# A change to a kernel

A Trainium2 kernel in Tile for eight cores. Each change is traced through the code before it is run; then its result is given, and at the end why.

## The inputs

From the reference program:

~~~python
kernel_name = 'mk_prb_d1_jaxref_r2_f980ef'
~~~

The reference program's inputs, by name, type and shape, before any split over the cores:

~~~text
L0_attn_x: bfloat16 [4, 2048, 512]
L0_attn_W_in: bfloat16 [2048, 512]
L0_attn_conv_w: bfloat16 [1024, 1, 4]
L0_attn_conv_b: bfloat16 [1024]
L0_attn_W_B: bfloat16 [64, 1024]
L0_attn_W_C: bfloat16 [1024, 64]
L0_attn_D_param: bfloat16 [1024]
L0_attn_W_out: bfloat16 [512, 1024]
L0_attn_ln_gamma: bfloat16 [512]
L0_attn_ln_beta: bfloat16 [512]
L0_ffn_gate_w: bfloat16 [8, 512]
L0_ffn_ln_gamma: bfloat16 [512]
L0_ffn_ln_beta: bfloat16 [512]
L0_ffn_fc1s: bfloat16 [8, 2048, 512]
L0_ffn_b1s: bfloat16 [8, 2048]
L0_ffn_fc2s: bfloat16 [8, 512, 2048]
L0_ffn_b2s: bfloat16 [8, 512]
~~~

## The kernel

This version passes the check below.

~~~python
import numpy as np
import ml_dtypes
import concourse.bass as bass
import concourse.tile as tile
from concourse.libnrt import PhysicalAddress, get_dma_mask_from_physical, logical_to_physical_core_id
from concourse import mybir
F32 = mybir.dt.float32
BF16 = mybir.dt.bfloat16
I32 = mybir.dt.int32
U32 = mybir.dt.uint32
ALU = mybir.AluOpType
ACTF = mybir.ActivationFunctionType
AXES = ("core_a", "core_b", "hbm")
GROUP = [list(range(8))]
def input_shard_spec():
    return {
        "L0_ffn_fc1s": (AXES, None, None),
        "L0_ffn_b1s": (AXES, None),
        "L0_ffn_fc2s": (AXES, None, None),
        "L0_ffn_b2s": (AXES, None),
    }
def kernel(tc, ins, outs):
    nc = tc.nc
    x = ins["L0_attn_x"]
    xf = x[:, :, :].flatten_outer_dims()
    out = outs[0][:, :, :].flatten_outer_dims()
    W_in, W_out = ins["L0_attn_W_in"], ins["L0_attn_W_out"]
    W_B, W_C = ins["L0_attn_W_B"], ins["L0_attn_W_C"]
    pid = nc.partition_id()
    P = 128
    pp = np.arange(P)
    tab = {}
    cols = []
    def add(name, a):
        tab[name] = (sum(c.shape[1] for c in cols), a.shape[1])
        cols.append(a.astype(np.float32))
    add("ones", np.ones((P, P)))
    add("tri", (pp[:, None] < pp[None, :]) * 1.0)
    add("ident", np.eye(P))
    add("G", ((pp[:, None] // 8) == np.arange(16)[None, :]) * 1.0)
    NPASS = 7
    add("kstep", np.stack([(pp // 8 + 1) * 16.0 ** -(i + 1) for i in range(NPASS)], 1))
    add("p64", pp[:, None] * 64)
    add("ip1", pp[:, None] + 1 + 128 * np.arange(8)[None, :])
    add("ccol", np.tile(np.arange(64)[None, :], (P, 1)))
    add("mhalf", np.full((P, 8), -0.5))
    cst_np = np.concatenate(cols, 1)
    cst_d = nc.inline_tensor(cst_np, name="cst_tab")
    iota_d = nc.inline_tensor(np.arange(1024, dtype=np.float32)[None, :], name="iota_tab")
    idb_d = nc.inline_tensor(np.eye(P).astype(ml_dtypes.bfloat16), name="idb_tab")
    dec_d = nc.inline_tensor(
        np.tile((0.95 ** np.arange(1, 1025, dtype=np.float64))[None, :], (64, 1)).astype(np.float32), name="dec_tab")
    odd_d = nc.inline_tensor(
        np.tile((np.arange(8) % 2)[:, None], (1, P)).astype(np.float32), name="odd_tab")
    v_all = nc.dram_tensor("v_all", [8192], F32)
    h_all = nc.dram_tensor("h_all", [8, 64], F32)
    CW = (128,) * 4
    CO = (0, 128, 256, 384)
    dense = [nc.dram_tensor(f"dense{i}", [8192, w], BF16) for i, w in enumerate(CW)]
    from contextlib import ExitStack
    with ExitStack() as ctx:
        cp = ctx.enter_context(tc.sbuf_pool(name="const", bufs=1))
        wp = ctx.enter_context(tc.sbuf_pool(name="work", bufs=2))
        ps_t = ctx.enter_context(tc.psum_pool(name="ps_t", bufs=2))
        ps_m = ctx.enter_context(tc.psum_pool(name="ps_m", bufs=4))
        ps_s = ctx.enter_context(tc.psum_pool(name="ps_s", bufs=2))
        warm = cp.tile([1, 2], F32, name="warm")
        nc.vector.memset(warm[:], 0.0)
        nc.scalar.activation(out=warm[:], in_=warm[:], func=ACTF.Silu)
        xo = cp.tile([P, 8, 512], BF16, name="xo")
        xsrc = xf[bass.ds(pid * 1024, 1024), :].rearrange("(p j) d -> p j d", p=P)
        idb = cp.tile([P, P], BF16, name="idb")
        nc.sync.dma_start(out=idb[:], in_=idb_d[:, :])
        wwk = cp.tile([P, 2048], BF16, name="wwk", tag="m4")
        win = wwk[:, 0:1024].rearrange("p (t d) -> p t d", t=2)
        nc.sync.dma_start(out=win, in_=W_in[bass.ds(pid * 256, 256), :].rearrange("(t p) d -> p t d", p=P))
        gw = cp.tile([8, 512], BF16, name="gw")
        nc.sync.dma_start(out=gw[:], in_=ins["L0_ffn_gate_w"][:, :])
        for h in range(2):
            nc.sync.dma_start(out=xo[:, h * 4:h * 4 + 4, :], in_=xsrc[:, h * 4:h * 4 + 4, :])
        cst = cp.tile([P, cst_np.shape[1]], F32, name="cst")
        nc.sync.dma_start(out=cst[:], in_=cst_d[:, :])
        def C(name):
            a, n = tab[name]
            return cst[:, a:a + n]
        halo = cp.tile([3, 512], BF16, name="halo")
        nc.sync.dma_start(out=halo[:], in_=xf[bass.ds((pid // 2) * 2048 + 1021, 3), :])
        odd = cp.tile([P, 1], F32, name="odd")
        nc.sync.dma_start(out=odd[:], in_=odd_d[bass.ds(pid, 1), :].rearrange("a p -> p a"))
        wO = cp.tile([P, 4, P], BF16, name="wO")
        nc.sync.dma_start(out=wO[:], in_=W_out[:, bass.ds(pid * 128, 128)].rearrange("(t p) c -> p t c", p=P))
        prm = cp.tile([40, P], BF16, name="prm")
        nc.sync.dma_start(out=prm[0:8, :], in_=ins["L0_attn_conv_b"][:].rearrange("(a p) -> a p", p=P))
        nc.sync.dma_start(out=prm[8:16, :], in_=ins["L0_attn_D_param"][:].rearrange("(a p) -> a p", p=P))
        nc.sync.dma_start(out=prm[16:32, :], in_=ins["L0_ffn_b1s"][:, :].rearrange("o (a p) -> (o a) p", p=P))
        nc.sync.dma_start(out=prm[32:36, :], in_=ins["L0_ffn_ln_gamma"][:].rearrange("(a p) -> a p", p=P))
        nc.sync.dma_start(out=prm[36:40, :], in_=ins["L0_ffn_ln_beta"][:].rearrange("(a p) -> a p", p=P))
        cwr = cp.tile([8, P, 4], BF16, name="cwr")
        nc.sync.dma_start(out=cwr[:], in_=ins["L0_attn_conv_w"][:, :, :].rearrange("(a p) o k -> a p (o k)", p=P))
        b2r = cp.tile([P, 512], BF16, name="b2r")
        nc.gpsimd.memset(b2r[:], 0.0)
        nc.sync.dma_start(out=b2r[0:1, :], in_=ins["L0_ffn_b2s"][:, :])
        bcw = cp.tile([P, 4096], BF16, name="bcw", tag="cl3")
        wB = bcw[0:64, 0:1024]
        nc.sync.dma_start(out=wB, in_=W_B[:, :])
        wC = bcw[:, 1024:1536].rearrange("p (t s) -> p t s", s=64)
        nc.sync.dma_start(out=wC, in_=W_C[:, :].rearrange("(t p) s -> p t s", p=P))
        lgb = cp.tile([P, 2, 512], BF16, name="lgb")
        nc.sync.dma_start(out=lgb[:, 0, :], in_=ins["L0_attn_ln_gamma"][:].partition_broadcast(P))
        nc.sync.dma_start(out=lgb[:, 1, :], in_=ins["L0_attn_ln_beta"][:].partition_broadcast(P))
        zero = cp.tile([P, 512], BF16, name="zero")
        nc.gpsimd.memset(zero[:], 0.0)
        onesb = cp.tile([P, P], BF16, name="onesb")
        nc.gpsimd.memset(onesb[:], 0.0)
        nc.gpsimd.memset(onesb[0:1, :], 1.0)
        nc.gpsimd.memset(bcw[64:128, 2048:4096], 0.0)
        eps = cp.tile([P, 1], F32, name="eps")
        nc.gpsimd.memset(eps[:], 1e-5)
        c95 = cp.tile([64, 1], F32, name="c95")
        nc.gpsimd.memset(c95[:], 0.95)
        iota = cp.tile([P, 1024], F32, name="iota")
        nc.sync.dma_start(out=iota[:], in_=iota_d[0, :].partition_broadcast(P))
        winb = wwk[:, 1024:2048].rearrange("p (k e) -> p k e", k=4)
        pt = ps_t.tile([P, 4, 2, P], BF16, tag="pt", name="pt")
        for dt in range(4):
            for t in range(2):
                nc.tensor.transpose(pt[:, dt, t, :], win[:, t, dt * 128:(dt + 1) * 128], idb[:])
        nc.scalar.copy(out=winb, in_=pt[:].rearrange("p k t q -> p k (t q)"))
        wot = cp.tile([P, 512], BF16, name="wot")
        pt = ps_t.tile([P, 4, P], BF16, tag="pt", name="pt")
        for t in range(4):
            nc.tensor.transpose(pt[:, t, :], wO[:, t, :], idb[:])
        nc.scalar.copy(out=wot[:], in_=pt[:].rearrange("p t q -> p (t q)"))
        winT = cp.tile([P, 8, 4, 256], BF16, name="winT", tag="big0")
        with tc.collective(replica_groups=GROUP, shared_outs=[winT[:]], sems=1, stream="w") as cc:
            (recv,) = cc.sems
            inc = cc.remote_dma_broadcast_einops(winT[:], winb, remote_sem=recv, repeat="R p k e -> S p R k e")
            wsend = cc.last_trigger
            cc.wait_inc(recv, inc, acquire=[winT[:]])
        def rstd_of(var_ap, shape, tag):
            r = wp.tile(shape, F32, tag=tag, name=tag)
            nc.vector.tensor_scalar(out=r[:], in0=var_ap, scalar1=1e-5, scalar2=None, op0=ALU.add)
            nc.gpsimd.tensor_tensor(out=r[:], in0=r[:], in1=cst[0:shape[0], tab["mhalf"][0]:tab["mhalf"][0] + shape[1]], op=ALU.pow)
            return r
        with tc.high_priority():
            st = cp.tile([P, 8, 6], F32, name="st")
            mv = cp.tile([P, 8, 2], F32, name="mv")
            for j in range(8):
                nc.vector.bn_stats(out=st[:, j, :], in_=xo[:, j, :])
            for j in range(8):
                nc.vector.bn_aggr(out=mv[:, j, :], in_=st[:, j, :])
            with tc.issue_after(wsend.ins):
                rstd = rstd_of(mv[:, :, 1], [P, 8], "rstd")
            sth = cp.tile([3, 6], F32, name="sth")
            mvh = cp.tile([3, 2], F32, name="mvh")
            nc.vector.bn_stats(out=sth[:], in_=halo[:])
            nc.vector.bn_aggr(out=mvh[:], in_=sth[:])
            with tc.issue_after(wsend.ins):
                rh = rstd_of(mvh[:, 1:2], [3, 1], "rh")
            gT = cp.tile([P, 4, 9], BF16, name="gT")
            nc.vector.memset(gT[:, :, 8:9], 1.0)
            pt = ps_t.tile([P, 4, 8], BF16, tag="pt", name="pt")
            for dt in range(4):
                nc.tensor.transpose(pt[:, dt, :], gw[:, dt * 128:(dt + 1) * 128], idb[0:8, 0:8])
            nc.scalar.copy(out=gT[:, :, 0:8], in_=pt[:])
            gsum = cp.tile([P, 8], F32, name="gsum")
            pg = ps_s.tile([P, 8], F32, tag="ps", name="pg")
            onesbb = cp.tile([P, P], BF16, name="onesbb")
            nc.vector.memset(onesbb[:], 1.0)
            for dt in range(4):
                nc.tensor.matmul(pg[:], lhsT=onesbb[:], rhs=gT[:, dt, 0:8], start=dt == 0, stop=dt == 3)
            nc.scalar.copy(out=gsum[:], in_=pg[:])
            xT = cp.tile([P, 4, 1024], BF16, name="xT", tag="x0")
            for dt in range(4):
                pt = ps_t.tile([P, 8, P], BF16, tag="pt", name="pt")
                for j in range(8):
                    nc.tensor.transpose(pt[:, j, :], xo[:, j, dt * 128:(dt + 1) * 128], idb[:])
                eng = nc.scalar.copy
                eng(out=xT[:, dt, :], in_=pt[:].rearrange("p j q -> p (j q)"))
            psc = ps_s.tile([P, 8, 8], F32, tag="ps", name="psc")
            for j in range(8):
                for dt in range(4):
                    nc.tensor.matmul(psc[:, j, :], lhsT=xT[:, dt, j * 128:(j + 1) * 128], rhs=gT[:, dt, 0:8],
                                     start=dt == 0, stop=dt == 3)
            sc = cp.tile([P, 8, 8], F32, name="sc")
            tmp = cp.tile([P, 8, 8], F32, name="tmp")
            nc.vector.tensor_tensor(out=tmp[:], in0=mv[:, :, 0:1].to_broadcast([P, 8, 8]),
                                    in1=gsum[:].unsqueeze(1).to_broadcast([P, 8, 8]), op=ALU.mult)
            nc.vector.tensor_tensor(out=sc[:], in0=psc[:], in1=tmp[:], op=ALU.subtract)
            nc.vector.tensor_tensor(out=sc[:], in0=sc[:], in1=rstd[:].unsqueeze(2).to_broadcast([P, 8, 8]), op=ALU.mult)
            nc.scalar.activation(out=sc[:], in_=sc[:], func=ACTF.Tanh)
            nc.vector.tensor_scalar(out=sc[:], in0=sc[:], scalar1=1.0, scalar2=0.5, op0=ALU.add, op1=ALU.mult)
            vT = cp.tile([8, 1024], F32, name="vT", tag="t4a")
            for h in range(2):
                pv = ps_s.tile([8, 4, P], F32, tag="ps", name="pv")
                for j in range(4):
                    lpv = nc.tensor.transpose(pv[:, j, :], sc[:, h * 4 + j, :], C("ident"))
                nc.vector.tensor_copy(out=vT[:].rearrange("e (q j) -> e j q", j=8)[:, h * 4:(h + 1) * 4, :], in_=pv[:])
            with tc.collective(replica_groups=GROUP, shared_outs=[v_all[:]], sems=1, stream="v") as cc:
                (recv,) = cc.sems
                inc = cc.remote_dma_broadcast_einops(v_all[:], vT[:], remote_sem=recv, rearrange="R S t -> S (R t)")
                vsend = cc.last_trigger
                cc.wait_inc(recv, inc, acquire=[v_all[:]])
        T = cp.tile([P, 129], F32, name="T")
        vA = T[:, 64:128]
        vB = cp.tile([P, 1024], F32, name="vB", tag="t4b")
        with tc.high_priority():
            nc.vector.tensor_copy(out=T[:, 128:129], in_=C("p64"))
            vld = nc.sync.dma_start(out=vB[:], in_=v_all[:].rearrange("(q t) -> q t", q=8).unsqueeze(0).to_broadcast([16, 8, 1024]))
            vld = nc.sync.dma_start(out=vA, in_=v_all[:].rearrange("(p c) -> p c", p=P))
        f2 = cp.tile([P, 4, 2048], BF16, name="f2", tag="nat0")
        def clear(i):
            dmas = []
            w = CW[i]
            for q in range(4):
                dmas.append(nc.sync.dma_start(
                    out=dense[i][q * 2048:(q + 1) * 2048, :].rearrange("(p r) c -> p (r c)", p=P).rearrange("p (a b) -> p a b", b=512),
                    in_=zero[:].unsqueeze(1).to_broadcast([P, w // 32, 512])))
            return dmas
        f1 = cp.tile([P, 16, 512], BF16, name="f1", tag="nat1")
        with tc.issue_after(vld.ins):
            nc.sync.dma_start(out=f1[:], in_=ins["L0_ffn_fc1s"][0].rearrange("(t p) d -> p t d", p=P))
            nc.sync.dma_start(out=f2[:], in_=ins["L0_ffn_fc2s"][0].rearrange("(t p) f -> p t f", p=P))
            lz = (clear(0) + clear(1))[-1]
        xn = cp.tile([P, 8, 512], BF16, name="xn", tag="xn")
        base = xo
        for j in range(8):
            nc.vector.tensor_scalar(out=xn[:, j, :], in0=xo[:, j, :], scalar1=mv[:, j, 0:1], scalar2=rstd[:, j:j + 1],
                                    op0=ALU.subtract, op1=ALU.mult)
        with tc.issue_after(vsend.ins):
            for j in range(8):
                nc.gpsimd.tensor_tensor(out=base[:, j, :], in0=xn[:, j, :], in1=xo[:, j, :], op=ALU.add)
                nc.gpsimd.tensor_tensor(out=base[:, j, :], in0=base[:, j, :], in1=lgb[:, 1, :], op=ALU.add)
        nc.vector.tensor_scalar(out=rh[:], in0=rh[:], scalar1=odd[0:3, :], scalar2=None, op0=ALU.mult)
        xh = cp.tile([3, 512], BF16, name="xh")
        nc.vector.tensor_scalar(out=xh[:], in0=halo[:], scalar1=mvh[:, 0:1], scalar2=rh[:], op0=ALU.subtract, op1=ALU.mult)
        xnT = cp.tile([P, 4, 1024], BF16, name="xnT", tag="x1")
        xhT = cp.tile([P, 4, 3], BF16, name="xhT")
        with tc.issue_after(lpv.ins):
            for dt in range(4):
                pt = ps_t.tile([P, 8, P], BF16, tag="pt", name="pt")
                for j in range(8):
                    nc.tensor.transpose(pt[:, j, :], xn[:, j, dt * 128:(dt + 1) * 128], idb[:])
                (nc.vector.tensor_copy if dt % 2 else nc.scalar.copy)(out=xnT[:, dt, :].rearrange("p (q j) -> p j q", j=8), in_=pt[:])
            pt = ps_t.tile([P, 4, 4], BF16, tag="pt", name="pt")
            for dt in range(4):
                nc.tensor.transpose(pt[:, dt, 0:3], xh[:, dt * 128:(dt + 1) * 128], idb[0:3, 0:3])
            nc.scalar.copy(out=xhT[:], in_=pt[:, :, 0:3])
        pp_ = cp.tile([P, 40], F32, name="pp")
        pt = ps_t.tile([P, 40], BF16, tag="pt", name="pt")
        nc.tensor.transpose(pt[:], prm[:], idb[0:40, 0:40])
        nc.scalar.copy(out=pp_[:], in_=pt[:])
        cb, Dp, b1, ga, be = pp_[:, 0:8], pp_[:, 8:16], pp_[:, 16:32], pp_[:, 32:36], pp_[:, 36:40]
        cw = cp.tile([P, 4, 8], F32, name="cw")
        pt = ps_t.tile([P, 4, 8], BF16, tag="pt", name="pt")
        for k in range(4):
            nc.tensor.transpose(pt[:, k, :], cwr[:, :, k], idb[0:8, 0:8])
        nc.scalar.copy(out=cw[:], in_=pt[:])
        def transpose_rows(dst, src, t0, n_inner, nt, engs):
            for k in range(n_inner):
                pt = ps_t.tile([P, nt, P], BF16, tag="pt", name="pt")
                for t in range(nt):
                    nc.tensor.transpose(pt[:, t, :], src[:, t0 + t, k * 128:(k + 1) * 128], idb[:])
                eng = engs[k % len(engs)]
                eng(out=dst[:, k, t0 * 128:(t0 + nt) * 128], in_=pt[:].rearrange("p t q -> p (t q)"))
        ACP, VCP = nc.scalar.copy, nc.vector.tensor_copy
        def win_t(row, dt):
            return winT[:, row // 256, dt, row % 256:row % 256 + 128]
        sg = cp.tile([P, 8, 1024], BF16, name="sg", tag="sg")
        xi = cp.tile([P, 8, 1028], BF16, name="xi", tag="xi")
        def project(row, c):
            pm = ps_m.tile([P, 512], F32, tag="pm", name="pm")
            for dt in range(4):
                pmm[0] = nc.tensor.matmul(pm[:], lhsT=win_t(row, dt), rhs=xnT[:, dt, c * 512:(c + 1) * 512], start=dt == 0, stop=dt == 3)
            return pm
        def unit(n):
            et, c = n % 16 // 2, n % 2
            pm = project((0 if n < 16 else 1024) + et * 128, c)
            if n < 16:
                nc.scalar.copy(out=xi[:, et, 4 + c * 512:4 + (c + 1) * 512], in_=pm[:])
            else:
                nc.scalar.activation(out=sg[:, et, c * 512:(c + 1) * 512], in_=pm[:], func=ACTF.Silu)
        last = [lpv]
        todo = iter(range(32))
        def units(k):
            with tc.issue_after(last[0].ins):
                for n in [n for _, n in zip(range(k), todo)]:
                    unit(n)
            last[0] = pmm[0]
        pmm = [None]
        ph = ps_s.tile([P, 8, 4], F32, tag="ps", name="ph")
        for et in range(8):
            for dt in range(4):
                nc.tensor.matmul(ph[:, et, 0:3], lhsT=win_t(et * 128, dt), rhs=xhT[:, dt, :], start=dt == 0, stop=dt == 3)
        nc.scalar.copy(out=xi[:, :, 1:4], in_=ph[:, :, 0:3])
        units(4)
        with tc.high_priority():
            lo = cp.tile([P, 1], F32, name="lo")
            nc.vector.memset(lo[:], 0.0)
            for i in range(NPASS):
                thr = wp.tile([P, 1], F32, name="thr")
                nc.vector.tensor_tensor(out=thr[:], in0=lo[:], in1=C("kstep")[:, i:i + 1], op=ALU.add)
                junk = wp.tile([P, 1024], BF16, name="junk", tag="t2", bufs=4)
                cnt = wp.tile([P, 1], F32, name="cnt")
                nc.vector.tensor_scalar(out=junk[:], in0=vB[:], scalar1=thr[:], scalar2=None, op0=ALU.is_ge, op1=ALU.add,
                                        accum_out=cnt[:])
                gc = wp.tile([P, 16], F32, name="gc")
                nc.vector.tensor_scalar(out=gc[:], in0=C("G"), scalar1=cnt[:], scalar2=None, op0=ALU.mult)
                pc = ps_s.tile([P, 16], F32, tag="ps", name="pc")
                with tc.issue_after(last[0].ins):
                    last[0] = nc.tensor.matmul(pc[:], lhsT=C("ones"), rhs=gc[:], start=True, stop=True)
                units(2)
                jk = wp.tile([P, 16], F32, name="jk")
                jj = wp.tile([P, 1], F32, name="jj")
                nc.vector.tensor_scalar(out=jk[:], in0=pc[:], scalar1=1023.5, scalar2=None, op0=ALU.is_ge, op1=ALU.add,
                                        accum_out=jj[:])
                nc.vector.scalar_tensor_tensor(out=lo[:], in0=jj[:], scalar=float(16.0 ** -(i + 1)), in1=lo[:],
                                               op0=ALU.mult, op1=ALU.add)
            gt = cp.tile([P, 64], F32, name="gt")
            eq = cp.tile([P, 64], F32, name="eq")
            c2 = cp.tile([P, 2], F32, name="c2")
            nc.vector.tensor_scalar(out=gt[:], in0=vA, scalar1=lo[:], scalar2=None, op0=ALU.is_gt, op1=ALU.add,
                                    accum_out=c2[:, 0:1])
            nc.vector.tensor_scalar(out=eq[:], in0=vA, scalar1=lo[:], scalar2=None, op0=ALU.is_equal, op1=ALU.add,
                                    accum_out=c2[:, 1:2])
            po = ps_s.tile([P, 1], F32, tag="ps", name="po")
            with tc.issue_after(last[0].ins):
                nc.tensor.matmul(po[:], lhsT=C("ones"), rhs=c2[:, 0:1], start=True, stop=False)
                last[0] = nc.tensor.matmul(po[:], lhsT=C("tri"), rhs=c2[:, 1:2], start=False, stop=True)
            units(1)
            one64 = C("ones")[:, 0:64]
            eqs = cp.tile([P, 64], F32, name="eqs")
            nc.vector.tensor_tensor_scan(out=eqs[:], data0=one64, data1=eq[:], initial=0.0, op0=ALU.mult, op1=ALU.add)
            room = cp.tile([P, 1], F32, name="room")
            nc.vector.tensor_scalar(out=room[:], in0=po[:], scalar1=-1.0, scalar2=1024.5, op0=ALU.mult, op1=ALU.add)
            nc.vector.scalar_tensor_tensor(out=eq[:], in0=eqs[:], scalar=room[:], in1=eq[:], op0=ALU.is_le, op1=ALU.mult)
            sel = gt
            nc.vector.tensor_tensor(out=sel[:], in0=gt[:], in1=eq[:], op=ALU.add)
            rank = eqs
            nc.vector.tensor_tensor_scan(out=rank[:], data0=one64, data1=sel[:], initial=0.0, op0=ALU.mult, op1=ALU.add)
            po = ps_s.tile([P, 1], F32, tag="ps", name="po")
            with tc.issue_after(last[0].ins):
                last[0] = nc.tensor.matmul(po[:], lhsT=C("tri"), rhs=rank[:, 63:64], start=True, stop=True)
            units(2)
            off = cp.tile([P, 2], F32, name="off")
            nc.vector.tensor_copy(out=off[:, 0:1], in_=po[:])
            nc.vector.tensor_tensor(out=off[:, 1:2], in0=off[:, 0:1], in1=rank[:, 63:64], op=ALU.add)
            nc.vector.scalar_tensor_tensor(out=T[:, 0:64], in0=rank[:], scalar=off[:, 0:1], in1=sel[:], op0=ALU.add, op1=ALU.mult)
            M = cp.tile([P, 1024], F32, name="M", tag="m4")
            for h in range(2):
                s = slice(h * 512, h * 512 + 512)
                nc.vector.tensor_scalar(out=M[:, s], in0=iota[:, s], scalar1=off[:, 0:1], scalar2=None, op0=ALU.is_ge)
                nc.vector.scalar_tensor_tensor(out=M[:, s], in0=iota[:, s], scalar=off[:, 1:2], in1=M[:, s], op0=ALU.is_lt, op1=ALU.mult)
            idx = cp.tile([P, 8], I32, name="idx")
            kw = cp.tile([P, 8], F32, name="kw")
            cc_ = cp.tile([P, 8], F32, name="cc_")
            jk2 = cp.tile([P, 64], F32, name="jk2")
            xg = cp.tile([P, 8, 512], BF16, name="xg", tag="x0")
            idxu = idx[:].bitcast(U32)
            Rv = cp.tile([P, 8, 128], F32, name="Rv", tag="t4a")
            for a0 in (0, 2, 4, 6):
                pm = ps_s.tile([P, 2, 129], F32, tag="ps", name="pmx")
                with tc.issue_after(last[0].ins):
                  for a in (0, 1):
                    last[0] = nc.tensor.matmul(pm[:, a, :], lhsT=M[:, (a0 + a) * 128:(a0 + a + 1) * 128], rhs=T[:], start=True, stop=True)
                for a in (0, 1):
                    nc.vector.scalar_tensor_tensor(out=jk2[:], in0=pm[:, a, 0:64], scalar=C("ip1")[:, a0 + a:a0 + a + 1], in1=C("ccol"),
                                                   op0=ALU.is_equal, op1=ALU.mult, accum_out=cc_[:, a0 + a:a0 + a + 1])
                lidx = nc.vector.tensor_tensor(out=idx[:, a0:a0 + 2], in0=cc_[:, a0:a0 + 2], in1=pm[:, :, 128], op=ALU.add)
                for a in (a0, a0 + 1):
                    gat = nc.gpsimd.indirect_dma_start(out=xg[:, a, :], out_offset=None, in_=xf,
                                                       in_offset=bass.IndirectOffsetOnAxis(ap=idxu[:, a:a + 1], axis=0),
                                                       oob_is_err=False)
                nc.scalar.copy(out=Rv[:, a0:a0 + 2, :], in_=pm[:, :, 0:128])
        f1T = cp.tile([P, 4, 2048], BF16, name="f1T", tag="big1")
        for g in range(8):
            units(2)
            with tc.issue_after(last[0].ins):
                pt = ps_t.tile([P, 8, P], BF16, tag="pt", name="pt")
                for t in range(8):
                    last[0] = nc.tensor.transpose(pt[:, t, :], f1[:, g // 4 * 8 + t, g % 4 * 128:(g % 4 + 1) * 128], idb[:])
                nc.scalar.copy(out=f1T[:, g % 4, g // 4 * 1024:(g // 4 + 1) * 1024], in_=pt[:].rearrange("p t q -> p (t q)"))
        with tc.issue_after(lz.ins):
            for d in clear(2) + clear(3):
                tc.add_manual_dep(d.ins, gat.ins.name, mybir.DependencyInfo(mybir.DependencyClass.Sync, mybir.DependencyReason.DATA),
                                  reason="the gathers first")
        u = xi[:, :, 4:1028]
        with tc.issue_after(lidx.ins):
            for et in range(8):
                for c in (1, 0):
                    acc = wp.tile([P, 512], F32, name="acc", tag="t2", bufs=4)
                    o = 1 + c * 512
                    nc.vector.tensor_scalar(out=acc[:], in0=xi[:, et, o:o + 512], scalar1=cw[:, 0, et:et + 1], scalar2=cb[:, et:et + 1],
                                            op0=ALU.mult, op1=ALU.add)
                    for k in range(1, 4):
                        nc.vector.scalar_tensor_tensor(out=acc[:], in0=xi[:, et, o + k:o + k + 512], scalar=cw[:, k, et:et + 1],
                                                       in1=acc[:], op0=ALU.mult, op1=ALU.add)
                    th = wp.tile([P, 512], BF16, name="th")
                    nc.scalar.activation(out=th[:], in_=acc[:], func=ACTF.Tanh, scale=0.5)
                    nc.vector.tensor_scalar(out=th[:], in0=th[:], scalar1=1.0, scalar2=None, op0=ALU.add)
                    lcv = nc.gpsimd.tensor_tensor(out=u[:, et, c * 512:(c + 1) * 512], in0=th[:], in1=acc[:], op=ALU.mult)
        Dh = cp.tile([P, 8], F32, name="Dh")
        nc.vector.tensor_scalar(out=Dh[:], in0=Dp, scalar1=0.5, scalar2=None, op0=ALU.mult)
        yg = xg
        yT = cp.tile([P, 4, 1024], BF16, name="yT", tag="x1")
        sg2 = cp.tile([P, 8, 6], F32, name="sg2")
        mv2 = cp.tile([P, 8, 2], F32, name="mv2")
        r2 = cp.tile([P, 8], F32, name="r2")
        with tc.high_priority():
            for h in range(2):
                hs_ = slice(h * 4, h * 4 + 4)
                with tc.issue_after(lidx.ins):
                    for a in range(h * 4, h * 4 + 4):
                        nc.vector.bn_stats(out=sg2[:, a, :], in_=xg[:, a, :])
                        nc.vector.bn_aggr(out=mv2[:, a, :], in_=sg2[:, a, :])
                nc.vector.tensor_scalar(out=r2[:, hs_], in0=mv2[:, hs_, 1], scalar1=1.0 + 1e-5, scalar2=1e-10, op0=ALU.mult, op1=ALU.add)
                nc.gpsimd.tensor_tensor(out=r2[:, hs_], in0=r2[:, hs_], in1=C("mhalf")[:, hs_], op=ALU.pow)
                for a in range(h * 4, h * 4 + 4):
                    nc.vector.tensor_scalar(out=yg[:, a, :], in0=xg[:, a, :], scalar1=mv2[:, a, 0:1], scalar2=r2[:, a:a + 1],
                                            op0=ALU.subtract, op1=ALU.mult)
        def expert_in(h):
            with tc.high_priority(), tc.issue_after(last[0].ins):
                for dt in range(4):
                    pt = ps_t.tile([P, 4, P], BF16, tag="pt", name="pt")
                    for a in range(4):
                        nc.tensor.transpose(pt[:, a, :], yg[:, h * 4 + a, dt * 128:(dt + 1) * 128], idb[:])
                    o, i_ = yT[:, dt, h * 512:(h + 1) * 512], pt[:].rearrange("p a q -> p (a q)")
                    if dt % 2:
                        nc.vector.tensor_scalar(out=o, in0=i_, scalar1=ga[:, dt:dt + 1], scalar2=be[:, dt:dt + 1], op0=ALU.mult, op1=ALU.add)
                    else:
                        nc.scalar.activation(out=o, in_=i_, func=ACTF.Identity, scale=ga[:, dt:dt + 1], bias=be[:, dt:dt + 1])
        for a in range(8):
            nc.vector.scalar_tensor_tensor(out=jk2[:], in0=Rv[:, a, 0:64], scalar=C("ip1")[:, a:a + 1], in1=Rv[:, a, 64:128],
                                           op0=ALU.is_equal, op1=ALU.mult, accum_out=kw[:, a:a + 1])
        f2T = cp.tile([P, 16, 512], BF16, name="f2T", tag="f2T")
        hTs = [cp.tile([P, 8, 1024], BF16, name="hTa", tag="big0")]
        def expert1(ft, c):
            pm = ps_m.tile([P, 512], F32, tag="pm", name="pm")
            for dt in range(4):
                mm = nc.tensor.matmul(pm[:], lhsT=f1T[:, dt, ft * 128:(ft + 1) * 128], rhs=yT[:, dt, c * 512:(c + 1) * 512],
                                      start=dt == 0, stop=dt == 3)
            nc.scalar.activation(out=hTs[ft // 8][:, ft % 8, c * 512:(c + 1) * 512], in_=pm[:], func=ACTF.Gelu_apprx_tanh,
                                 bias=b1[:, ft:ft + 1])
            return mm
        def fc2_t(g):
            pt = ps_t.tile([P, 2, 512], BF16, tag="pt", name="pt")
            for h in range(2):
                for t in range(4):
                    ft = g * 2 + h
                    nc.tensor.transpose(pt[:, h, t * 128:(t + 1) * 128], f2[:, t, ft * 128:(ft + 1) * 128], idb[:])
            ACP(out=f2T[:, g * 2:g * 2 + 2, :], in_=pt[:])
        expert_in(0)
        for c in range(2):
            for ft in range(8):
                last[0] = expert1(ft, c)
                if ft % 2:
                    fc2_t(c * 4 + ft // 2)
                if (ft, c) == (4, 0):
                    expert_in(1)
        hTs.append(cp.tile([P, 8, 1024], BF16, name="hTb", tag="nat0"))
        for ft in range(8, 16):
            for c in range(2):
                expert1(ft, c)
        with tc.high_priority():
            wBT = bcw[:, 1536:2048].rearrange("p (t s) -> p t s", s=64)
            pt = ps_t.tile([P, 8, 64], BF16, tag="pt", name="pt")
            for t in range(8):
                nc.tensor.transpose(pt[:, t, :], wB[:, t * 128:(t + 1) * 128], idb[0:64, 0:64])
            VCP(out=wBT, in_=pt[:])
            wCT = bcw[0:64, 2048:3072]
            pt = ps_t.tile([64, 8, P], BF16, tag="pt", name="pt")
            for t in range(8):
                nc.tensor.transpose(pt[:, t, :], wC[:, t, :], idb[:])
            VCP(out=wCT, in_=pt[:].rearrange("s t q -> s (t q)"))
            bu = cp.tile([64, 1024], F32, name="bu", tag="t4a")
            for c in range(2):
                pm = ps_m.tile([64, 512], F32, tag="pm", name="pm")
                for et in range(8):
                    nc.tensor.matmul(pm[:], lhsT=wBT[:, et, :], rhs=u[:, et, c * 512:(c + 1) * 512], start=et == 0, stop=et == 7)
                nc.vector.tensor_scalar(out=bu[:, c * 512:(c + 1) * 512], in0=pm[:], scalar1=0.025, scalar2=None, op0=ALU.mult)
            hs = bu
            nc.vector.tensor_tensor_scan(out=hs[:], data0=c95[:].to_broadcast([64, 1024]), data1=bu[:], initial=0.0,
                                         op0=ALU.mult, op1=ALU.add)
            phe = ps_s.tile([1, 64], F32, tag="ps", name="phe")
            nc.tensor.matmul(phe[:], lhsT=hs[:, 1023:1024], rhs=cst[0:64, tab["ident"][0]:tab["ident"][0] + 64], start=True, stop=True)
            hrow = cp.tile([1, 64], F32, name="hrow")
            nc.vector.tensor_copy(out=hrow[:], in_=phe[:])
            with tc.collective(replica_groups=GROUP, shared_outs=[h_all[:, :]], sems=1, stream="h") as cc:
                (recv,) = cc.sems
                inc = cc.remote_dma_broadcast_einops(h_all[:, :], hrow[:], remote_sem=recv, repeat="R o s -> S (R o) s")
                hsend = cc.last_trigger
                cc.wait_inc(recv, inc, acquire=[h_all[:, :]])
            dec = cp.tile([64, 1024], F32, name="dec", tag="t4b")
            nc.sync.dma_start(out=dec[:], in_=dec_d[:, :])
            car = cp.tile([64, 1], F32, name="car")
            nc.sync.dma_start(out=car[:], in_=h_all[bass.ds((pid // 2) * 2, 1), :].rearrange("a s -> s a"))
            nc.vector.tensor_scalar(out=car[:], in0=car[:], scalar1=odd[0:64, :], scalar2=None, op0=ALU.mult)
            hsb = bcw[0:64, 3072:4096]
            nc.vector.scalar_tensor_tensor(out=hsb, in0=dec[:], scalar=car[:], in1=hs[:], op0=ALU.mult, op1=ALU.add)
        woT = cp.tile([P, 8, 512], BF16, name="woT", tag="x1")
        with tc.issue_after(hsend.ins):
            with tc.collective(replica_groups=GROUP, shared_outs=[woT[:]], sems=1, stream="wo") as cc:
                (recv,) = cc.sems
                inc = cc.remote_dma_broadcast_einops(woT[:], wot[:], remote_sem=recv, repeat="R p d -> S p R d")
                cc.wait_inc(recv, inc, acquire=[woT[:]])
        arv = {}
        ocp = []
        scat = {}
        def expert2(h, a):
            w, o = CW[h], CO[h]
            pm = ps_m.tile([P, w], F32, tag="pm", name="pm")
            for ft in range(16):
                nc.tensor.matmul(pm[:], lhsT=hTs[ft // 8][:, ft % 8, a * 128:(a + 1) * 128], rhs=f2T[:, ft, o:o + w],
                                 start=ft == 0, stop=False)
            nc.tensor.matmul(pm[:], lhsT=onesb[:], rhs=b2r[:, o:o + w], start=False, stop=True)
            oo = wp.tile([P, 128], BF16, name="oo", bufs=8)
            ocp.append(nc.scalar.activation(out=oo[:, 0:w], in_=pm[:], func=ACTF.Copy, scale=kw[:, a:a + 1]))
            sct = nc.gpsimd.indirect_dma_start(out=dense[h][:, :], out_offset=bass.IndirectOffsetOnAxis(ap=idxu[:, a:a + 1], axis=0),
                                               in_=oo[:, 0:w], in_offset=None, oob_is_err=False)
            for one in scat.setdefault(h, []):
                tc.declare_no_dep(sct.ins, one.ins, reason="a list names a token once, so its rows do not overlap")
            scat[h].append(sct)
        def exchange(h):
            w = CW[h]
            for g, tag in enumerate((("big1",), ("nat1",), ("sg",), ("big1",))[h]):
                n = 8
                t = cp.tile([P, 8, n, w], BF16, name=f"arv{h}{g}", tag=tag)
                arv[h, g] = t
                with tc.collective(replica_groups=GROUP, shared_outs=[t[:]], sems=1, stream=f"a{h}{g}") as cc:
                    (recv,) = cc.sems
                    inc = cc.remote_dma_broadcast_einops(
                        t[:], dense[h][:, :].rearrange("(s p j) c -> s p j c", p=P, j=8)[:, :, g * n:(g + 1) * n, :],
                        remote_sem=recv, rearrange="R S p j c -> S p R j c")
                    cc.wait_inc(recv, inc, acquire=[t[:]])
        yy = u
        ylast = []
        def state_out(et):
            for c in range(2):
                pm = ps_m.tile([P, 512], F32, tag="pm", name="pm")
                nc.tensor.matmul(pm[:], lhsT=bcw[:, 2048 + et * 128:2048 + (et + 1) * 128], rhs=bcw[:, 3072 + c * 512:3072 + (c + 1) * 512], start=True, stop=True)
                s = slice(c * 512, (c + 1) * 512)
                nc.vector.scalar_tensor_tensor(out=yy[:, et, s], in0=u[:, et, s], scalar=Dh[:, et:et + 1], in1=pm[:],
                                               op0=ALU.mult, op1=ALU.add)
                ylast.append(nc.vector.tensor_tensor(out=yy[:, et, s], in0=yy[:, et, s], in1=sg[:, et, s], op=ALU.mult))
        def presum(i, q):
            A = arv[i, 0][:, :, q * 4:q * 4 + 4, :].rearrange("p r j c -> p r (j c)")
            for n in (4, 2, 1):
                nc.vector.tensor_tensor(out=A[:, 0:n], in0=A[:, 0:n], in1=A[:, n:2 * n], op=ALU.add)
            part = base[:, q * 4:q * 4 + 4, i * 128:i * 128 + 128]
            nc.vector.tensor_tensor(out=part, in0=arv[i, 0][:, 0, q * 4:q * 4 + 4, :], in1=part, op=ALU.add)
        ets = iter(range(8))
        with tc.manual_schedule(engines={mybir.EngineType.PE}):
            for h in range(4):
                for a in range(8):
                    expert2(h, a)
                    if (h, a) in ((0, 6), (0, 7), (1, 1), (1, 2), (1, 4), (1, 5), (1, 7), (2, 0)):
                        state_out(next(ets))
                    if h == 3 and a in (0, 1):
                        with tc.issue_after(ylast[-1].ins):
                            presum(0, a)
                exchange(h)
        with tc.issue_after(ylast[-1].ins):
            presum(1, 0)
            presum(1, 1)
        stz = cp.tile([P, 8, 6], F32, name="stz")
        mvz = cp.tile([P, 8, 2], F32, name="mvz")
        rss = {}
        with tc.issue_after(ocp[2].ins):
            nc.scalar.activation(out=warm[:], in_=warm[:], func=ACTF.Sqrt)
        def attend(j):
            if j % 2 == 0:
                rss[j // 2] = wp.tile([P, 2, 256], BF16, name="rs", bufs=4)
            pm = ps_m.tile([P, 512], F32, tag="pm", name="pm")
            for ct in range(8):
                nc.tensor.matmul(pm[:], lhsT=yy[:, ct, :].rearrange("p (q j) -> p j q", j=8)[:, j, :], rhs=woT[:, ct, :],
                                 start=ct == 0, stop=False)
            nc.tensor.matmul(pm[:], lhsT=idb[:], rhs=xn[:, j, :], start=False, stop=True)
            nc.vector.bn_stats(out=stz[:, j, :], in_=pm[:])
            nc.vector.bn_aggr(out=mvz[:, j, :], in_=stz[:, j, :])
            sd = wp.tile([P, 1], F32, name="sd")
            nc.scalar.activation(out=sd[:], in_=mvz[:, j, 1:2], func=ACTF.Sqrt, bias=eps[:])
            rz = wp.tile([P, 1], F32, name="rz")
            nc.vector.reciprocal(out=rz[:], in_=sd[:])
            nb = wp.tile([P, 1], F32, name="nb")
            nc.vector.scalar_tensor_tensor(out=nb[:], in0=mvz[:, j, 0:1], scalar=-1.0, in1=rz[:], op0=ALU.mult, op1=ALU.mult)
            zn = wp.tile([P, 512], BF16, name="zn")
            nc.scalar.activation(out=zn[:], in_=pm[:], func=ACTF.Identity, scale=rz[:], bias=nb[:])
            nc.vector.tensor_tensor(out=zn[:], in0=zn[:], in1=lgb[:, 0, :], op=ALU.mult)
            nc.vector.tensor_tensor(out=rss[j // 2][:, j % 2, :], in0=zn[:, 0:256], in1=base[:, j, 0:256], op=ALU.add)
            nc.vector.tensor_tensor(out=base[:, j, 256:512], in0=zn[:, 256:512], in1=base[:, j, 256:512], op=ALU.add)
        big = {}
        place = {(0, 0): ("nat0", 0), (0, 1): ("nat0", 1), (0, 2): ("f2T", 0), (0, 3): ("f2T", 1),
                 (1, 0): ("big0", 0), (1, 1): ("big0", 1), (1, 2): ("nat1", 0), (1, 3): ("nat1", 1)}
        def col_of(h, k):
            tag, n = place[h, k]
            if tag not in big:
                big[tag] = cp.tile([P, 2, 8, 512], BF16, name=f"col_{tag}", tag=tag)
            return big[tag][:, n]
        def combine(h, k):
            if h == 0:
                rs = rss[k]
            else:
                rs = wp.tile([P, 2, 256], BF16, name="rt", bufs=4)
                pm = ps_m.tile([P, 2, 256], F32, tag="pm", name="pm")
                for i in (2, 3):
                    for r in range(8):
                        nc.tensor.matmul(pm[:, :, (i - 2) * 128:(i - 1) * 128], lhsT=idb[:], rhs=arv[i, 0][:, r, k * 2:k * 2 + 2, :],
                                         start=r == 0, stop=r == 7)
                nc.vector.tensor_tensor(out=rs[:], in0=pm[:], in1=base[:, k * 2:k * 2 + 2, 256:512], op=ALU.add)
            col = col_of(h, k)
            ov = out.rearrange("(r p j) c -> p r j c", p=P, j=8)[:, :, k * 2:k * 2 + 2, h * 256:(h + 1) * 256]
            with tc.collective(replica_groups=GROUP, shared_outs=[col], sems=1, stream=f"c{h}{k}") as cc:
                (recv,) = cc.sems
                for arm in tc.SwitchCoreId([mybir.EngineType.Pool, mybir.EngineType.SP]):
                    lg = arm.logical
                    rank = lg % 8
                    pas = [logical_to_physical_core_id(lg - rank + i, arm.node_id_4 & 1, trn_type="TRN2") for i in range(8)]
                    me, to = pas[rank], pas[0]
                    dst = PhysicalAddress.from_phys(to)
                    if rank:
                        cc.remote_dma(col[:, rank, :], rs[:].rearrange("p j c -> p (j c)"), remote_sem=recv, pid=dst.pnc, routing_id=arm.pa.rid,
                                      dma_engine_mask=get_dma_mask_from_physical(me, to))
                    else:
                        cc.wait_entry_barrier(synchronizes=[col])
                        n = sum(bin(get_dma_mask_from_physical(i, to)).count("1") for i in pas[1:])
                        cc.wait_inc(recv, n, acquire=[col])
                        nc.sync.dma_start(out=ov[:, 0], in_=rs[:])
                        for jj in range(2):
                            nc.sync.dma_start(out=ov[:, 1:8, jj], in_=col[:, 1:8, jj * 256:(jj + 1) * 256])
        for step in ("a0", "a1", "c00", "a2", "a3", "c01", "a4", "c10", "c11", "a5", "c02", "c12", "a6", "a7", "c03", "c13"):
            if step[0] == "a":
                attend(int(step[1]))
            else:
                combine(int(step[1]), int(step[2]))
~~~

## The check

Each version is built for the chip and then run in the instruction-level simulator with its race detector on. The run must end, and the outputs must be finite and agree with the reference within bounds. A version can fail by a data race, a semaphore race, a deadlock, NaN or inf, wrong values, a read of memory that it has not written, or a refusal by the build. The simulator fills memory that was never written with NaN and refuses most reads of bytes that still belong to an earlier tile. Tile gives a tile its slot at its first write; tiles of one tag take their slots in the order in which the code first writes them, while other ready work may be reordered; a deadlock over slots is found when the kernel is built.

## Change 1, to the kernel above

~~~diff
--- before.py
+++ after.py
@@ -180,7 +180,7 @@
             psc = ps_s.tile([P, 8, 8], F32, tag="ps", name="psc")
             for j in range(8):
                 for dt in range(4):
-                    nc.tensor.matmul(psc[:, j, :], lhsT=xT[:, dt, j * 128:(j + 1) * 128], rhs=gT[:, dt, 0:8],
+                    lsc = nc.tensor.matmul(psc[:, j, :], lhsT=xT[:, dt, j * 128:(j + 1) * 128], rhs=gT[:, dt, 0:8],
                                      start=dt == 0, stop=dt == 3)
             sc = cp.tile([P, 8, 8], F32, name="sc")
             tmp = cp.tile([P, 8, 8], F32, name="tmp")
@@ -236,7 +236,7 @@
         nc.vector.tensor_scalar(out=xh[:], in0=halo[:], scalar1=mvh[:, 0:1], scalar2=rh[:], op0=ALU.subtract, op1=ALU.mult)
         xnT = cp.tile([P, 4, 1024], BF16, name="xnT", tag="x1")
         xhT = cp.tile([P, 4, 3], BF16, name="xhT")
-        with tc.issue_after(lpv.ins):
+        with tc.issue_after(lsc.ins):
             for dt in range(4):
                 pt = ps_t.tile([P, 8, P], BF16, tag="pt", name="pt")
                 for j in range(8):
@@ -287,6 +287,13 @@
                 for n in [n for _, n in zip(range(k), todo)]:
                     unit(n)
             last[0] = pmm[0]
+        f1T = cp.tile([P, 4, 2048], BF16, name="f1T", tag="big1")
+        def fc1_t(g):
+            with tc.issue_after(last[0].ins):
+                pt = ps_t.tile([P, 8, P], BF16, tag="pt", name="pt")
+                for t in range(8):
+                    last[0] = nc.tensor.transpose(pt[:, t, :], f1[:, g // 4 * 8 + t, g % 4 * 128:(g % 4 + 1) * 128], idb[:])
+                nc.scalar.copy(out=f1T[:, g % 4, g // 4 * 1024:(g // 4 + 1) * 1024], in_=pt[:].rearrange("p t q -> p (t q)"))
         pmm = [None]
         ph = ps_s.tile([P, 8, 4], F32, tag="ps", name="ph")
         for et in range(8):
@@ -310,6 +317,8 @@
                 with tc.issue_after(last[0].ins):
                     last[0] = nc.tensor.matmul(pc[:], lhsT=C("ones"), rhs=gc[:], start=True, stop=True)
                 units(2)
+                if i:
+                    fc1_t(i - 1)
                 jk = wp.tile([P, 16], F32, name="jk")
                 jj = wp.tile([P, 1], F32, name="jj")
                 nc.vector.tensor_scalar(out=jk[:], in0=pc[:], scalar1=1023.5, scalar2=None, op0=ALU.is_ge, op1=ALU.add,
@@ -372,33 +381,28 @@
                                                        in_offset=bass.IndirectOffsetOnAxis(ap=idxu[:, a:a + 1], axis=0),
                                                        oob_is_err=False)
                 nc.scalar.copy(out=Rv[:, a0:a0 + 2, :], in_=pm[:, :, 0:128])
-        f1T = cp.tile([P, 4, 2048], BF16, name="f1T", tag="big1")
-        for g in range(8):
-            units(2)
-            with tc.issue_after(last[0].ins):
-                pt = ps_t.tile([P, 8, P], BF16, tag="pt", name="pt")
-                for t in range(8):
-                    last[0] = nc.tensor.transpose(pt[:, t, :], f1[:, g // 4 * 8 + t, g % 4 * 128:(g % 4 + 1) * 128], idb[:])
-                nc.scalar.copy(out=f1T[:, g % 4, g // 4 * 1024:(g // 4 + 1) * 1024], in_=pt[:].rearrange("p t q -> p (t q)"))
+        for g in (6, 7):
+            units(3)
+            fc1_t(g)
+        units(1)
         with tc.issue_after(lz.ins):
             for d in clear(2) + clear(3):
                 tc.add_manual_dep(d.ins, gat.ins.name, mybir.DependencyInfo(mybir.DependencyClass.Sync, mybir.DependencyReason.DATA),
                                   reason="the gathers first")
         u = xi[:, :, 4:1028]
-        with tc.issue_after(lidx.ins):
-            for et in range(8):
-                for c in (1, 0):
-                    acc = wp.tile([P, 512], F32, name="acc", tag="t2", bufs=4)
-                    o = 1 + c * 512
-                    nc.vector.tensor_scalar(out=acc[:], in0=xi[:, et, o:o + 512], scalar1=cw[:, 0, et:et + 1], scalar2=cb[:, et:et + 1],
-                                            op0=ALU.mult, op1=ALU.add)
-                    for k in range(1, 4):
-                        nc.vector.scalar_tensor_tensor(out=acc[:], in0=xi[:, et, o + k:o + k + 512], scalar=cw[:, k, et:et + 1],
-                                                       in1=acc[:], op0=ALU.mult, op1=ALU.add)
-                    th = wp.tile([P, 512], BF16, name="th")
-                    nc.scalar.activation(out=th[:], in_=acc[:], func=ACTF.Tanh, scale=0.5)
-                    nc.vector.tensor_scalar(out=th[:], in0=th[:], scalar1=1.0, scalar2=None, op0=ALU.add)
-                    lcv = nc.gpsimd.tensor_tensor(out=u[:, et, c * 512:(c + 1) * 512], in0=th[:], in1=acc[:], op=ALU.mult)
+        for et in range(8):
+            for c in (1, 0):
+                acc = wp.tile([P, 512], F32, name="acc", tag="t2", bufs=4)
+                o = 1 + c * 512
+                nc.vector.tensor_scalar(out=acc[:], in0=xi[:, et, o:o + 512], scalar1=cw[:, 0, et:et + 1], scalar2=cb[:, et:et + 1],
+                                        op0=ALU.mult, op1=ALU.add)
+                for k in range(1, 4):
+                    nc.vector.scalar_tensor_tensor(out=acc[:], in0=xi[:, et, o + k:o + k + 512], scalar=cw[:, k, et:et + 1],
+                                                   in1=acc[:], op0=ALU.mult, op1=ALU.add)
+                th = wp.tile([P, 512], BF16, name="th")
+                nc.scalar.activation(out=th[:], in_=acc[:], func=ACTF.Tanh, scale=0.5)
+                nc.vector.tensor_scalar(out=th[:], in0=th[:], scalar1=1.0, scalar2=None, op0=ALU.add)
+                lcv = nc.gpsimd.tensor_tensor(out=u[:, et, c * 512:(c + 1) * 512], in0=th[:], in1=acc[:], op=ALU.mult)
         Dh = cp.tile([P, 8], F32, name="Dh")
         nc.vector.tensor_scalar(out=Dh[:], in0=Dp, scalar1=0.5, scalar2=None, op0=ALU.mult)
         yg = xg
@@ -418,17 +422,16 @@
                 for a in range(h * 4, h * 4 + 4):
                     nc.vector.tensor_scalar(out=yg[:, a, :], in0=xg[:, a, :], scalar1=mv2[:, a, 0:1], scalar2=r2[:, a:a + 1],
                                             op0=ALU.subtract, op1=ALU.mult)
-        def expert_in(h):
+        def expert_in(h, dt):
             with tc.high_priority(), tc.issue_after(last[0].ins):
-                for dt in range(4):
-                    pt = ps_t.tile([P, 4, P], BF16, tag="pt", name="pt")
-                    for a in range(4):
-                        nc.tensor.transpose(pt[:, a, :], yg[:, h * 4 + a, dt * 128:(dt + 1) * 128], idb[:])
-                    o, i_ = yT[:, dt, h * 512:(h + 1) * 512], pt[:].rearrange("p a q -> p (a q)")
-                    if dt % 2:
-                        nc.vector.tensor_scalar(out=o, in0=i_, scalar1=ga[:, dt:dt + 1], scalar2=be[:, dt:dt + 1], op0=ALU.mult, op1=ALU.add)
-                    else:
-                        nc.scalar.activation(out=o, in_=i_, func=ACTF.Identity, scale=ga[:, dt:dt + 1], bias=be[:, dt:dt + 1])
+                pt = ps_t.tile([P, 4, P], BF16, tag="pt", name="pt")
+                for a in range(4):
+                    last[0] = nc.tensor.transpose(pt[:, a, :], yg[:, h * 4 + a, dt * 128:(dt + 1) * 128], idb[:])
+                o, i_ = yT[:, dt, h * 512:(h + 1) * 512], pt[:].rearrange("p a q -> p (a q)")
+                if dt % 2:
+                    nc.vector.tensor_scalar(out=o, in0=i_, scalar1=ga[:, dt:dt + 1], scalar2=be[:, dt:dt + 1], op0=ALU.mult, op1=ALU.add)
+                else:
+                    nc.scalar.activation(out=o, in_=i_, func=ACTF.Identity, scale=ga[:, dt:dt + 1], bias=be[:, dt:dt + 1])
         for a in range(8):
             nc.vector.scalar_tensor_tensor(out=jk2[:], in0=Rv[:, a, 0:64], scalar=C("ip1")[:, a:a + 1], in1=Rv[:, a, 64:128],
                                            op0=ALU.is_equal, op1=ALU.mult, accum_out=kw[:, a:a + 1])
@@ -449,14 +452,17 @@
                     ft = g * 2 + h
                     nc.tensor.transpose(pt[:, h, t * 128:(t + 1) * 128], f2[:, t, ft * 128:(ft + 1) * 128], idb[:])
             ACP(out=f2T[:, g * 2:g * 2 + 2, :], in_=pt[:])
-        expert_in(0)
+        for dt in range(4):
+            expert_in(0, dt)
+            units(1)
         for c in range(2):
             for ft in range(8):
-                last[0] = expert1(ft, c)
+                with tc.issue_after(last[0].ins):
+                    last[0] = expert1(ft, c)
                 if ft % 2:
                     fc2_t(c * 4 + ft // 2)
-                if (ft, c) == (4, 0):
-                    expert_in(1)
+                if c == 0 and ft >= 4:
+                    expert_in(1, ft - 4)
         hTs.append(cp.tile([P, 8, 1024], BF16, name="hTb", tag="nat0"))
         for ft in range(8, 16):
             for c in range(2):
~~~

### Trace

1. Hunks in order.
 - `lsc = nc.tensor.matmul(psc...)` names the last of the score matmuls.
 - The xnT/xhT block's `issue_after` moves from `lpv` to `lsc`: PE transposes into `ps_t` tag "pt", xnT in tag "x1".
 - `f1T` (tag "big1") is allocated earlier, and `fc1_t(g)` holds its transposes, one "pt" tile and one ACT copy each.
 - `if i: fc1_t(i - 1)` runs in the threshold loop.
 - The old g loop becomes `for g in (6, 7)` with `units(3)`, then `units(1)`.
 - The convolution loses `issue_after(lidx.ins)`; its tiles are acc (tag "t2", 4 slots) and th.
 - `expert_in(h)` becomes `expert_in(h, dt)`, with `last[0]` set to its transposes.
 - The calls become four `expert_in(0, dt)` with `units(1)` after each; `expert1` for ft < 8 gains `issue_after`; `expert_in(1, ft - 4)` runs at ft 4 to 7.

2. `lsc`. After the loops it is the matmul with j=7, dt=3. The block's transposes into xnT read xn, which needs mv and rstd, and neither depends on psc's consumers. The score path goes on through `sc`, Tanh, and transposes into pv in `ps_s`, while the xnT block uses `ps_t`. The edge points to an earlier PE instruction that needs nothing from this block, so no loop arises. `last = [lpv]` still stands, so the units remain behind `lpv`.

3. Names. `fc1_t` uses `f1`, `idb` and `last`. `f1` is allocated and loaded under `issue_after(vld.ins)` before the definition, and `last` is set above it. `project`, which `unit` calls, assigns `pmm[0]`, and `pmm = [None]` comes before the first `units(4)`. Each name has a value before its first call.

4. Does every f1T block still get written? In the threshold loop i=0 skips, i=1 runs g=0, i=3 runs g=2 and i=6 runs g=5. Then 6 and 7 follow. For g=5 the source is `f1[:, 8+t, 128:256]` and the destination `f1T[:, 1, 1024:2048]`. All eight values occur once, so f1T is complete before `expert1`.

5. Can `fc1_t` stall the threshold chain? At i=1 the transposes sit after the unit matmuls and wait for the f1 load, which follows `vld` on the sync engine; vB, which the chain needs anyway, comes from the earlier of the two vld loads. Their pt slot is freed by `nc.scalar.copy` into f1T. f1T is the first tile of "big1"; arv0 and arv3 follow much later in code. So the copy needs no other tile's release. No cycle here.

6. How many units remain where? `todo` holds 32. `units(4)` takes 0 to 3, the loop's seven calls take 4 to 17, `units(1)` takes 18, `units(2)` takes 19 and 20. After the change `units(3)` at g=6 takes 21 to 23, at g=7 24 to 26, and `units(1)` takes 27. Units 28, 29, 30 and 31 therefore run in the new loop:
 `expert_in(0, dt)` then `units(1)`.
 In the earlier version the g loop asked for 16 more and exhausted the iterator at 32, so no unit came after it. Every unit still runs, and unit 31 writes `sg[:, 7, 512:1024]`; the count is complete.

7. The convolution without `lidx`. Its acc tiles follow seven junk tiles in tag "t2" (four slots of 2048 bytes, 1024 BF16 or 512 F32). Order in the tag is the code order, and junk's only accessor is its own accumulating instruction. Could the in-place update spoil later reads? For c=1 it reads xi columns 513 to 1027 and writes 516 to 1027; for c=0 it reads 1 to 515 and writes 4 to 515. The c=0 reads stop below 516, so the pair is clean. Units 28 to 31 write sg, not xi. This hunk closes.

8. What do units 28 to 31 read? `project` has `rhs=xnT[:, dt, c * 512:(c + 1) * 512]`. xnT is `cp.tile([P, 4, 1024], BF16, name="xnT", tag="x1")`. The pool `cp` has `bufs=1`. And `yT = cp.tile([P, 4, 1024], BF16, name="yT", tag="x1")`. One slot serves both. Where is yT first written? In `expert_in(0, 0)`, at `nc.scalar.activation(out=o, ...)` with `o = yT[:, 0, 0:512]`. That stands in code before unit 28. So the question is whether the slot can pass to yT while four later units still read xnT.

9. A tile's release waits for all of its accessors, and xnT's accessors now include the matmuls of units 28 to 31. Hence the yT write for dt=0 must wait until unit 31's matmuls are done. This alone would only be a delay if unit 31 could run ahead. Trace what holds it.
 - dt=0: four transposes fill pt slot A. `last[0]` is the final one. Evacuation of A is the ACT write of yT, which waits for xnT's release. Unit 28 is behind those transposes on PE and can run; its pm goes to `ps_m` and is drained by Silu.
 - dt=1: transposes fill pt slot B, behind unit 28. Evacuation is `nc.vector.tensor_scalar(out=o, ...)` into yT, also waiting. Unit 29 can run.
 - dt=2: `ps_t` has `bufs=2`, so a third pt needs the release of A or B, and these depend on the writes of yT in dt=0 and dt=1. The transposes cannot start.
 - Unit 30 is traced under `issue_after(last[0].ins)` with `last[0]` the dt=2 transpose, so its matmuls must follow it. dt=3 is behind unit 30, and unit 31 behind dt=3.

10. The ring: yT's first write needs xnT's release; the release needs units 30 and 31; unit 30 needs the dt=2 transposes; those need pt slot A or B; both need a write of yT. Might other "pt" users free a slot? The slots A and B are held by tiles whose only readers are the two yT writes, so nothing else frees them. Could a scheduler's reordering avoid it? The unit edges to the transposes are explicit, and yT's place after xnT in "x1" is fixed. Even with a differently ordered pt supply, a third tile written in between would have to precede dt=2 in code, and A and B would still be held ahead of it. Does `tc.high_priority()` help? It alters preference only.

11. Remaining places. `expert_in(1, ft - 4)` at ft 4 to 7 writes yT columns 512 to 1023 in four dt steps, complete before c=1 begins to read them. `issue_after` on `expert1` points to earlier PE work. When `units` is called with the iterator empty it would set `last[0]` back to an older matmul, but here the last call takes unit 31, so that does not occur. Operands of the moved instructions are those of the earlier form, and no space grows.

12. Weighing. The one fault is the slot ring over tags "x1" and "pt", closed by the explicit edges from units 30 and 31. It holds on every schedule, and slot deadlocks are found at build time, ahead of any simulated value or race. The forecast is that the build stops on a deadlock.

Verdict before the run: it deadlocks (chance of passing: 3 in 100).

### Result

The version deadlocked.

~~~text
concourse.bass_interp.DeadlockException: Deadlock detected!
Tile arv00_1704 (needed by I-1706, InstRemoteDMABroadcastHostgenTriggerAnt from kernel.py::535) is waiting for a slot of tag 'big1' of pool 'const' (bufs=1); all of that tag's slots are held by f1T_438.
Tile arv20_2132 (needed by I-2134, InstRemoteDMABroadcastHostgenTriggerAnt from kernel.py::535) is waiting for a slot of tag 'sg' of pool 'const' (bufs=1); all of that tag's slots are held by sg_436.
Tile yT_1052 (needed by I-1099, InstActivation from kernel.py::434) is waiting for a slot of tag 'x1' of pool 'const' (bufs=1); all of that tag's slots are held by xnT_377.
Tile pt_1118 (needed by I-1119, InstMatmult from kernel.py::429) is waiting for a slot of tag 'pt' (without tag= or offset=, a tile's tag is its name) of pool 'ps_t' (bufs=2); all of that tag's slots are held by pt_1094, pt_1106.
If the tiles on a line above must be live at the same time, raise bufs= for their tag or give some of them another tag.
Core 0, ins I-1120, InstMatmult from kernel.py::429 deadlocked waiting for instruction I-1119, InstMatmult from kernel.py::429 to start in instruction I-1120
Core 0, ins I-1121, InstMatmult from kernel.py::429 deadlocked waiting for instruction I-1120, InstMatmult from kernel.py::429 to start in instruction I-1121
Core 0, ins I-1123, InstActivation from kernel.py::434 deadlocked waiting for instruction I-1120, InstMatmult from kernel.py::429 to complete in instruction I-1123
Core 0, ins I-1123, InstActivation from kernel.py::434 deadlocked waiting for instruction I-1122, InstMatmult from kernel.py::429 to complete in instruction I-1123
Core 0, ins I-1123, InstActivation from kernel.py::434 deadlocked waiting for instruction I-1121, InstMatmult 
~~~

## Trying a fix

Step 10's ring: yT_1052 waits for x1 behind xnT_377, while pt_1118 waits behind pt_1094 and pt_1106. yT needs a slot free before `expert_in(0, 0)`. The 16384-byte nat1 slot, left by f1 after `fc1_t(7)`, supplies it and keeps the interleaved units.

~~~diff
--- before.py
+++ after.py
@@ -407,5 +407,5 @@
         nc.vector.tensor_scalar(out=Dh[:], in0=Dp, scalar1=0.5, scalar2=None, op0=ALU.mult)
         yg = xg
-        yT = cp.tile([P, 4, 1024], BF16, name="yT", tag="x1")
+        yT = cp.tile([P, 4, 1024], BF16, name="yT", tag="nat1")
         sg2 = cp.tile([P, 8, 6], F32, name="sg2")
         mv2 = cp.tile([P, 8, 2], F32, name="mv2")
~~~

All f1 reads stand before the first yT write and wait on no later pt tile, so slots A and B drain. The order in nat1 becomes f1, yT, arv10, col_nat1, with expert1 ahead of the exchange; woT follows xnT in x1. The 8192-byte yT adds no space. The remaining risk is a second fault hidden by the build's stop, such as a ring through another tag, which looks unlikely. Chance of passing: 90 in 100.

The patched version passed the check.

The pass confirms that yT in "nat1" breaks the ring, and that no other ring, race or wrong value shows in this check; the patched version was not run on a chip. The patch cures the fault. It keeps every hunk and gives up no overlap of the change: the fc1 transposes already precede `expert_in(0, 0)` on PE. The hunks were not tested singly, and the code shows no other place to mend.

## Why change 1 failed

The rule that decides is Tile's: a tile gets a slot of its tag only after the last accessor of the slot's holder. Before the change the g loop used up `todo`, so unit 31 and with it the last read of xnT stood in the code before the first write of yT. No reader of xnT then waited for a pt slot that only a write of yT could free; after the change units 30 and 31 do, through the dt=2 transposes.

On a chip. The build stops while the instructions are being ordered, so no program exists and nothing reaches a chip.

The trace in hindsight. Steps 8 to 10 decided it, and the message bears them out. Recounted: 4 + 14 + 1 + 2 + 3 + 3 + 1 = 28 units before `expert_in`, leaving 28 to 31, as step 6 has it.

To carry over. When work is moved later past the first write of another tile that takes the old tile's slot, check whether that work still reads or writes the old tile and whether an ordering edge, a data dependence or a wait for another slot puts it behind something that needs the new one.
